# Filler matmuls on the tensor engine between the waits of the attention phase, written into PSUM banks between two uses

A Trainium2 kernel in raw Bass, reviewed for correctness before it was run.

## The reference

~~~python
import numpy as np
import jax
import jax.numpy as jnp
def _softmax(x, axis=-1):
    return jax.nn.softmax(x, axis=axis)
def _gelu(x):
    return jax.nn.gelu(x, approximate=True)
def _silu(x):
    return jax.nn.silu(x)
def _sigmoid(x):
    return jax.nn.sigmoid(x)
def _layernorm(x, axis=-1, eps=1e-05):
    m = jnp.mean(x, axis=axis, keepdims=True)
    v = jnp.var(x, axis=axis, keepdims=True)
    return (x - m) / jnp.sqrt(v + eps)
def _scatter_add(tgt, idx, src, axis=0):
    return tgt.at[idx].add(src)
def _segment_sum(src, seg, n):
    return jax.ops.segment_sum(src, seg, n)
kernel_name = 'mk_flamingo_gated_d1_seqx_r8_f01f62'
def setup_inputs(seed: int=0):
    np.random.seed(seed)
    _w = jnp.asarray
    def _rec_inputs():
        import jax
        import jax.numpy as jnp
        _rk = jax.random.key(seed)
        x = -0.000125 + 0.9999 * jax.random.normal(jax.random.fold_in(_rk, 1), (4, 256, 256), jnp.float32)
        _lenS = 256 - jax.random.randint(jax.random.fold_in(_rk, 7), (4,), 0, max(1, 256 // 4) + 1, jnp.int32)
        _lenS2 = 256 - jax.random.randint(jax.random.fold_in(_rk, 8), (4,), 0, max(1, 256 // 4) + 1, jnp.int32)
        fside_BxS2xS2_0 = -3.05549e-07 + 0.0199987 * jax.random.normal(jax.random.fold_in(_rk, 11), (4, 256, 256), jnp.float32)
        _ctx_1024P = jax.random.normal(jax.random.fold_in(_rk, 12), (4, 16, 128), jnp.float32)
        _ctx_1024c = jax.random.dirichlet(jax.random.fold_in(_rk, 512), 0.3 * jnp.ones((16,), jnp.float32), (4, 256))
        _ctx_1024t = jnp.einsum('bsk,bkd->bsd', _ctx_1024c, _ctx_1024P)
        _ctx_1024t = _ctx_1024t * jax.lax.rsqrt(jnp.mean(jnp.square(_ctx_1024t)) + 1e-12) * 0.953939
        ctx_1024 = 6.82029e-06 + 0.0200006 * (_ctx_1024t + 0.3 * jax.random.normal(jax.random.fold_in(_rk, 612), (4, 256, 128), jnp.float32))
        _g = jax.random.normal(jax.random.fold_in(_rk, 9001), (2, 1), jnp.float32)
        _g = jnp.sign(_g) * jnp.maximum(jnp.abs(_g), 1.0) + (_g == 0) * 1.0
        g_xattn = _g[0]
        g_ffn = _g[1]
        return (x, fside_BxS2xS2_0, ctx_1024, g_xattn, g_ffn)
    x, fside_BxS2xS2_0, ctx_1024, g_xattn, g_ffn = _rec_inputs()
    def _L0_xattn_setup():
        import jax, jax.numpy as jnp
        import numpy as np
        EPS = 1e-06
        QMAX = 127.0
        def _smooth_quant_linear(x, w):
            amax_x = jnp.max(jnp.abs(x), axis=0)
            amax_w = jnp.max(jnp.abs(w), axis=0)
            s = jnp.sqrt(jnp.maximum(amax_x, EPS) / jnp.maximum(amax_w, EPS))
            s = jnp.maximum(s, EPS)
            xs = x / s
            ws = w * s
            x_scale = jnp.maximum(jnp.max(jnp.abs(xs), axis=-1, keepdims=True), EPS) / QMAX
            w_scale = jnp.maximum(jnp.max(jnp.abs(ws), axis=-1, keepdims=True), EPS) / QMAX
            x_q = jnp.clip(jnp.round(xs / x_scale), -QMAX, QMAX)
            w_q = jnp.clip(jnp.round(ws / w_scale), -QMAX, QMAX)
            return x_q @ w_q.T * x_scale * w_scale.T
        def _expert_forward(xe, guw, dw):
            h = _smooth_quant_linear(xe, guw)
            gate, up = jnp.split(h, 2, axis=-1)
            a = jax.nn.silu(gate) * up
            return _smooth_quant_linear(a, dw)
        key = jax.random.key(seed)
        k1, k2, k3 = jax.random.split(key, 3)
        E, T, D, I = (8, 256, 256, 128)
        x = jax.random.normal(k1, (E, T, D), dtype=jnp.float32)
        gate_up_weight = jax.random.normal(k2, (E, 2 * I, D), dtype=jnp.float32) * 0.02
        down_weight = jax.random.normal(k3, (E, D, I), dtype=jnp.float32) * 0.02
        return {'x': x, 'gate_up_weight': gate_up_weight, 'down_weight': down_weight}
    _L0_xattn_all = _L0_xattn_setup()
    _L0_xattn_in = {k: v for k, v in _L0_xattn_all.items() if k in ()}
    del _L0_xattn_all
    def _L0_ffn_setup():
        import jax, jax.numpy as jnp
        import numpy as np
        B, S, H, I, E, K, R = (4, 128, 256, 896, 8, 2, 64)
        SCALING = 16.0 / 64.0
        key = jax.random.key(seed)
        ks = jax.random.split(key, 14)
        rn = lambda k, shape, sc: jax.random.normal(k, shape, jnp.float32) * sc
        x = rn(ks[0], (B, S, H), 1.0)
        expert_wealth = jnp.full((E,), 100.0, jnp.float32)
        conf_W = rn(ks[1], (E, H), 0.02)
        conf_b = ((jnp.arange(E) - E / 2.0) * 0.1).astype(jnp.float32)
        base_gate = rn(ks[2], (H, I), H ** (-0.5))
        base_up = rn(ks[3], (H, I), H ** (-0.5))
        base_down = rn(ks[4], (I, H), I ** (-0.5))
        gate_A = rn(ks[5], (E, H, R), H ** (-0.5))
        gate_B = rn(ks[6], (E, R, I), 0.01)
        up_A = rn(ks[7], (E, H, R), H ** (-0.5))
        up_B = rn(ks[8], (E, R, I), 0.01)
        down_A = rn(ks[9], (E, I, R), I ** (-0.5))
        down_B = rn(ks[10], (E, R, H), 0.01)
        return {'hidden_states': x, 'expert_wealth': expert_wealth, 'conf_W': conf_W, 'conf_b': conf_b, 'base_gate': base_gate, 'base_up': base_up, 'base_down': base_down, 'gate_A': gate_A, 'gate_B': gate_B, 'up_A': up_A, 'up_B': up_B, 'down_A': down_A, 'down_B': down_B}
    _L0_ffn_all = _L0_ffn_setup()
    _L0_ffn_in = {k: v for k, v in _L0_ffn_all.items() if k in ('expert_wealth', 'conf_W', 'conf_b', 'base_gate', 'base_up', 'base_down', 'gate_A', 'gate_B', 'up_A', 'up_B', 'down_A', 'down_B')}
    del _L0_ffn_all
    return {'x': x, 'fside_BxS2xS2_0': fside_BxS2xS2_0, 'ctx_1024': ctx_1024, 'g_xattn': g_xattn, 'g_ffn': g_ffn, 'L0_ffn_expert_wealth': _L0_ffn_in['expert_wealth'], 'L0_ffn_conf_W': _L0_ffn_in['conf_W'], 'L0_ffn_conf_b': _L0_ffn_in['conf_b'], 'L0_ffn_base_gate': _L0_ffn_in['base_gate'], 'L0_ffn_base_up': _L0_ffn_in['base_up'], 'L0_ffn_base_down': _L0_ffn_in['base_down'], 'L0_ffn_gate_A': _L0_ffn_in['gate_A'], 'L0_ffn_gate_B': _L0_ffn_in['gate_B'], 'L0_ffn_up_A': _L0_ffn_in['up_A'], 'L0_ffn_up_B': _L0_ffn_in['up_B'], 'L0_ffn_down_A': _L0_ffn_in['down_A'], 'L0_ffn_down_B': _L0_ffn_in['down_B']}
def reference(x, fside_BxS2xS2_0, ctx_1024, g_xattn, g_ffn, L0_ffn_expert_wealth, L0_ffn_conf_W, L0_ffn_conf_b, L0_ffn_base_gate, L0_ffn_base_up, L0_ffn_base_down, L0_ffn_gate_A, L0_ffn_gate_B, L0_ffn_up_A, L0_ffn_up_B, L0_ffn_down_A, L0_ffn_down_B):
    import jax
    import jax.numpy as jnp
    def _L0_xattn_ref(x, gate_up_weight, down_weight):
        import jax, jax.numpy as jnp
        import numpy as np
        EPS = 1e-06
        QMAX = 127.0
        def _smooth_quant_linear(x, w):
            amax_x = jnp.max(jnp.abs(x), axis=0)
            amax_w = jnp.max(jnp.abs(w), axis=0)
            s = jnp.sqrt(jnp.maximum(amax_x, EPS) / jnp.maximum(amax_w, EPS))
            s = jnp.maximum(s, EPS)
            xs = x / s
            ws = w * s
            x_scale = jnp.maximum(jnp.max(jnp.abs(xs), axis=-1, keepdims=True), EPS) / QMAX
            w_scale = jnp.maximum(jnp.max(jnp.abs(ws), axis=-1, keepdims=True), EPS) / QMAX
            x_q = jnp.clip(jnp.round(xs / x_scale), -QMAX, QMAX)
            w_q = jnp.clip(jnp.round(ws / w_scale), -QMAX, QMAX)
            return x_q @ w_q.T * x_scale * w_scale.T
        def _expert_forward(xe, guw, dw):
            h = _smooth_quant_linear(xe, guw)
            gate, up = jnp.split(h, 2, axis=-1)
            a = jax.nn.silu(gate) * up
            return _smooth_quant_linear(a, dw)
        return jax.vmap(_expert_forward)(x, gate_up_weight, down_weight)
    def _L0_ffn_ref(hidden_states, expert_wealth, conf_W, conf_b, base_gate, base_up, base_down, gate_A, gate_B, up_A, up_B, down_A, down_B):
        import jax, jax.numpy as jnp
        import numpy as np
        B, S, H, I, E, K, R = (4, 128, 256, 896, 8, 2, 64)
        SCALING = 16.0 / 64.0
        x = hidden_states
        conf = jax.nn.sigmoid(jnp.einsum('bsh,eh->bse', x, conf_W) + conf_b)
        bids = conf * expert_wealth
        top_bids, sel = jax.lax.top_k(bids, K)
        routing = jax.nn.softmax(top_bids, axis=-1)
        base_g = jnp.einsum('bsh,hi->bsi', x, base_gate)
        base_u = jnp.einsum('bsh,hi->bsi', x, base_up)
        out = jnp.zeros_like(x)
        for e in range(E):
            g = base_g + x @ gate_A[e] @ gate_B[e] * SCALING
            u = base_u + x @ up_A[e] @ up_B[e] * SCALING
            h = jax.nn.silu(g) * u
            oe = h @ base_down + h @ down_A[e] @ down_B[e] * SCALING
            we = jnp.sum(routing * (sel == e), axis=-1)
            out = out + we[..., None] * oe
        return out
    x = x + jnp.tanh(g_xattn[0]) * _L0_xattn_ref(_layernorm(x, axis=-1), fside_BxS2xS2_0, ctx_1024)
    x = x + jnp.tanh(g_ffn[0]) * _L0_ffn_ref(_layernorm(x, axis=-1), L0_ffn_expert_wealth, L0_ffn_conf_W, L0_ffn_conf_b, L0_ffn_base_gate, L0_ffn_base_up, L0_ffn_base_down, L0_ffn_gate_A, L0_ffn_gate_B, L0_ffn_up_A, L0_ffn_up_B, L0_ffn_down_A, L0_ffn_down_B)
    return x
_drawn_inputs = setup_inputs
def setup_inputs(seed=0):
    import zlib
    import numpy as np
    out = dict(_drawn_inputs(seed))
    spreads = {'L0_ffn_expert_wealth': (100.0, 0.6)}
    factors = {'fside_BxS2xS2_0': 5.904,
     'ctx_1024': 5.792,
     'L0_ffn_conf_W': 7.166,
     'L0_ffn_conf_b': 4.886,
     'L0_ffn_gate_A': 5.682,
     'L0_ffn_gate_B': 5.668,
     'L0_ffn_up_A': 5.858,
     'L0_ffn_up_B': 5.821,
     'L0_ffn_down_A': 5.927,
     'L0_ffn_down_B': 5.881}
    for name, (base, spread) in spreads.items():
        noise = np.random.default_rng([zlib.crc32(name.encode()), seed]).standard_normal(out[name].shape)
        drawn = base * np.exp(spread * noise) if base else spread * noise
        out[name] = jnp.asarray(drawn.astype(out[name].dtype))
    for name, factor in factors.items():
        out[name] = (out[name] * factor).astype(out[name].dtype)
    return out
~~~

## The kernel before

This version passed the check below.

Parts that the change does not touch are left out, as marked.

~~~python
from contextlib import ExitStack
import concourse.bass as bass
from concourse import mybir
ALU = mybir.AluOpType
ACT = mybir.ActivationFunctionType
F32 = mybir.dt.float32
F32R = mybir.dt.float32r
I32 = mybir.dt.int32
U32 = mybir.dt.uint32
BF16 = mybir.dt.bfloat16
AX_X = mybir.AxisListType.X
P = 128
EPS = 1e-6
LN_EPS = 1e-5
QMAX = 127.0
ROUND = 1.5 * 2.0 ** 23
BIG = 3.0e38
GE = 2
def pair_tiles(pairs, groups):
    return (pairs + groups * (P - 1)) // P
def products_of(m):
    def split_product(outs, hi, lo, whi, wlo, first, last):
        n = len(outs)
        for i in range(n):
            m.matmul(outs[i], hi, whi[i], start=first, stop=False, skip_group_check=True)
        for i in range(n):
            m.matmul(outs[i], hi, wlo[i], start=False, stop=False, skip_group_check=True)
        for i in range(n):
            ins = m.matmul(outs[i], lo, whi[i], start=False, stop=last, skip_group_check=True)
        return ins
    return split_product
def build(nc, x, fside, ctxw, g_xattn, g_ffn, wealth, conf_W, conf_b,
          base_gate, base_up, base_down, gate_A, gate_B, up_A, up_B, down_A, down_B, xn, gun, yg, out):
    NB, S, H = x.shape
    I2 = ctxw.shape[2]
    E, _, R = gate_A.shape
    I = base_gate.shape[1]
    ER = E * R
    SCALING = 16.0 / 64.0
    TB = S // P
    NT = NB * TB
    HC, EC, IC = H // P, ER // P, I // P
    IH = I // 2
    K = 2
    NG = K * NT
    PAIRS = NG * P
    G = E // GE
    GR = GE * R
    PT = pair_tiles(PAIRS, G)
# ... lines 50 to 53 left out
    with stack:
        def sem(name):
            return stack.enter_context(nc.semaphore(name))
        def sb(name, shape, dt=F32, scope=stack):
            return scope.enter_context(nc.sbuf_tensor(name, shape, dt))
        def ps(name, shape, dt=F32, scope=stack):
            return scope.enter_context(nc.psum_tensor(name, shape, dt))
        xs_all = sb("x_resid", [P, NT, H])
        ident = sb("ident", [P, P])
        identb = sb("identb", [P, P], BF16)
        stage1 = ExitStack()
        with stage1:
# ... lines 66 to 79 left out
        RING, RW = 6, 512
# ... lines 81 to 194 left out
        with psum:
            A = [ps(f"bank{i}", [P, 512], F32, psum) for i in range(8)]
# ... lines 197 to 208 left out
        s_whi, s_wlo = sem("s_whi"), sem("s_wlo")
        s_wT, s_cT, s_wamax, s_camax = sem("s_wT"), sem("s_cT"), sem("s_wamax"), sem("s_camax")
        s_var, s_rstd, s_xn = sem("s_var"), sem("s_rstd"), sem("s_xn")
        s_xT1, s_xamax, s_ratio, s_srs, s_bc = sem("s_xT1"), sem("s_xamax"), sem("s_ratio"), sem("s_srs"), sem("s_bc")
        s_smooth, s_inv1, s_tx, s_tw = sem("s_smooth"), sem("s_inv1"), sem("s_tx"), sem("s_tw")
        s_txT, s_twT, s_qx, s_qw = sem("s_txT"), sem("s_twT"), sem("s_qx"), sem("s_qw")
        s_mm1, s_wbc, s_wrow, s_deq1, s_sg, s_a = sem("s_mm1"), sem("s_wbc"), sem("s_wrow"), sem("s_deq1"), sem("s_sg"), sem("s_a")
        s_aT, s_aamax, s_ratio2, s_srs2, s_bc2 = sem("s_aT"), sem("s_aamax"), sem("s_ratio2"), sem("s_srs2"), sem("s_bc2")
        s_smooth2, s_inv2, s_sc2g, s_gate = sem("s_smooth2"), sem("s_inv2"), sem("s_sc2g"), sem("s_gate")
        s_t2, s_t2T, s_q2T, s_mm2, s_cbc, s_crow = sem("s_t2"), sem("s_t2T"), sem("s_q2T"), sem("s_mm2"), sem("s_cbc"), sem("s_crow")
        s_deq2, s_x1 = sem("s_deq2"), sem("s_x1")
        s_bg, s_bu, s_bgc, s_buc = sem("s_bg"), sem("s_bu"), sem("s_bgc"), sem("s_buc")
# ... lines 221 to 260 left out
        CH_A = len(chunks)
# ... lines 262 to 264 left out
        CH_DA = len(chunks)
# ... lines 266 to 270 left out
        CH_U = len(chunks)
        for g in range(G):
            add_rows(up_B[GE * g:GE * (g + 1)].rearrange("e r i -> (e r) i"), WBu_hi[:, g, :], WBu_lo[:, g, :])
        CH_B = len(chunks)
# ... lines 275 to 281 left out
        NCH = len(chunks)
# ... lines 283 to 285 left out
        PRE = NT - 2
# ... lines 287 to 289 left out
        def base_bank(t, gu):
            return pU if t >= TB and gu else pG
        def alpha(b):
            return A[2 * b]
        def beta(b):
            return A[2 * b + 1]
        def dequantised(b):
# ... lines 297 to 324 left out
        def _(pool):
# ... lines 326 to 331 left out
            pool.wait_ge(s_ident, 1)
            g.tensor_copy(identb[:, :], ident[:, :]).then_inc(s_identb, 1)
            g.memset(before[:, :], 1.0).then_inc(s_before0, 1)
            pool.wait_ge(s_before0, 1)
# ... lines 336 to 359 left out
            lo_done = [0]
            def lo(count):
                for _ in range(count):
                    split_lo(lo_done[0])
                    lo_done[0] += 1
            def deviations(b, wide, made, root, rooted):
                ts = slice(TB * b, TB * (b + 1))
                pool.wait_ge(made, b + 1)
                g.tensor_tensor(root[:, ts], wide[:, ts], half[:, 0, 0:TB], ALU.pow).then_inc(rooted, 1)
            def deviations1(b):
                deviations(b, spread, s_var, rstd, s_rstd)
            def deviations2(b):
                deviations(b, spread2, s_var2, rstd2, s_rstd2)
            def roots1(b):
                pool.wait_ge(s_ratio, b + 1)
                g.tensor_tensor(s_rs[:, b], tmp8[:, b, :].unsqueeze(1).to_broadcast([P, 2, HC]), half[:, :, :], ALU.pow).then_inc(s_srs, 1)
            def gated(b):
                pool.wait_ge(s_sg, b + 1)
                hq = dequantised(b)
                g.tensor_tensor(q2[:, b, 0:2, :], hq[:, :, 0:I2], hq[:, :, I2:2 * I2], ALU.mult).then_inc(s_a, 1)
            def roots2(b):
                pool.wait_ge(s_ratio2, b + 1)
                g.tensor_tensor(s_rs2[:, b], tmp4[:, b:b + 1].to_broadcast([P, 2]), half[:, :, 0], ALU.pow).then_inc(s_srs2, 1)
            pool.wait_ge(s_half, 2)
            deviations1(0)
# ... lines 385 to 456 left out
        def _(act):
# ... lines 458 to 461 left out
            a.dma_start(cW[:, :], conf_W).then_inc(d_small, 16)
            a.dma_start(rows[:, 0, :], conf_b.rearrange("(a e) -> a e", a=1).to_broadcast([P, E])).then_inc(d_small, 16)
            a.dma_start(rows[:, 1, :], wealth.rearrange("(a e) -> a e", a=1).to_broadcast([P, E])).then_inc(d_small, 16)
            a.dma_start(gin[:, 0:1], g_xattn.rearrange("(a e) -> a e", a=1).to_broadcast([P, 1])).then_inc(d_small, 16)
            a.dma_start(gin[:, 1:2], g_ffn.rearrange("(a e) -> a e", a=1).to_broadcast([P, 1])).then_inc(d_small, 16)
            def split(count, end=CH_1):
                for _ in range(count):
                    if done[0] >= end:
                        break
# ... lines 471 to 492 left out
            def integers_x(b):
                act.wait_ge(s_txT, b + 1)
                a.activation(qT[:, b, 0].rearrange("p c s -> p (c s)"), alpha(b)[:, :], ACT.Identity, bias=rounder[:, 1:2]).then_inc(s_qx, 1)
            def integers_w(b):
                act.wait_ge(s_twT, b + 1)
                a.activation(qT[:, b, 1].rearrange("p c s -> p (c s)"), beta(b)[:, :], ACT.Identity, bias=rounder[:, 1:2]).then_inc(s_qw, 1)
            def scales_w(b):
                act.wait_ge(s_wbc, b + 1)
                a.copy(row_scales(b), beta(b)[:, 0:S]).then_inc(s_wrow, 1)
            def silu1(b):
                act.wait_ge(s_deq1, b + 1)
# ... lines 504 to 510 left out
            def integers2(b):
                act.wait_ge(s_t2T, b + 1)
                a.activation(rows_T(b).rearrange("p a s -> p (a s)"), alpha(b)[:, :], ACT.Identity, bias=rounder[:, 1:2]).then_inc(s_q2T, 1)
            def scales_c(b):
                act.wait_ge(s_cbc, b + 1)
                a.copy(row_scales(b), alpha(b)[:, 0:S]).then_inc(s_crow, 1)
            def x2_hi(b):
                act.wait_ge(s_x2Tp, b + 1)
                a.dma_start(xn[b * S:(b + 1) * S, :].rearrange("(t p) h -> p t h", p=P), q1[:, 0:2, b, :]).then_inc(d_xn, 16)
                a.copy(x2T_hi[:, b].rearrange("p c s -> p (c s)"), alpha(b)[:, :]).then_inc(s_x2hi, 1)
            def conf_rows(b):
                act.wait_ge(s_confT, b + 1)
                a.copy(confT[:, b, :], beta(b)[0:E, 0:S]).then_inc(s_confTc, 1)
            def base_out(t):
                for gu in range(2):
# ... lines 526 to 666 left out
            def z_hi(j, first=False):
# ... lines 668 to 670 left out
                a.copy(zT_hi[:, :], pX[:, 0:P]).then_inc(s_zhi, 1)
            def tile(j, back2=True, back3=True, last=False):
                g = group(j - 1)
                h_hi(j - 1, not back2)
# ... lines 675 to 683 left out
            x_hi(0)
            xa_hi(0, first=True)
            a.activation(warm[:, :], gates[:, 0:1], ACT.Silu).then_inc(s_warm, 1)
            x_hi(1)
# ... lines 688 to 694 left out
            with act.Fori(3, PT - 1) as j:
                tile(j)
            tile(PT - 1, last=True)
            g = group(PT - 1)
            h_hi(PT - 1)
# ... lines 700 to 709 left out
        def _(dve):
# ... lines 711 to 717 left out
            def weights_amax(b):
                dve.wait_ge(s_wT, b + 1)
                v.tensor_reduce(amx_w[:, b, :, 0], alpha(b)[:, :].rearrange("p (c s) -> p c s", c=HC), AX_X, ALU.max,
                                apply_absolute_value=True).then_inc(s_wamax, 1)
                dve.wait_ge(s_wamax, b + 1)
                link(v.tensor_reduce(rcp_w[:, b, :], amx_w[:, b, :, :], AX_X, ALU.max))
                link(v.reciprocal(rcp_w[:, b, :], rcp_w[:, b, :]))
            def context_amax(b):
                dve.wait_ge(s_cT, b + 1)
                c = beta(b)[:, S + 8:S + 9]
                link(v.tensor_reduce(c, beta(b)[:, 0:S], AX_X, ALU.max, apply_absolute_value=True))
                link(v.tensor_scalar(c, c, EPS, None, ALU.max))
                v.reciprocal(rcp_c[:, b:b + 1], c).then_inc(s_camax, 1)
            def statistics(b, raw_, out_, wide, made):
                ts = range(TB * b, TB * (b + 1))
                for t in ts:
# ... lines 734 to 738 left out
                mine = out_[:, TB * b:TB * (b + 1), :]
                v.tensor_reduce(wide[:, TB * b:TB * (b + 1)], mine[:, :, 1:3], AX_X, ALU.add).then_inc(made, 1)
            def stats1(b):
                dve.wait_ge(d_x[b], 16)
# ... lines 743 to 756 left out
            def rows_amax(b):
                dve.wait_ge(s_xT1, b + 1)
                x_ = beta(b)[:, S + 16:S + 16 + HC]
                v.tensor_reduce(x_, alpha(b)[:, :].rearrange("p (c s) -> p c s", c=HC), AX_X, ALU.max,
                                apply_absolute_value=True).then_inc(s_xamax, 1)
                dve.wait_ge(s_xamax, b + 1)
                link(v.scalar_tensor_tensor(out=x_, in0=x_, scalar=EPS, in1=rcp_w[:, b, :], op0=ALU.max, op1=ALU.mult))
                v.tensor_scalar(tmp8[:, b, :], x_, EPS * EPS, None, ALU.max).then_inc(s_ratio, 1)
# ... lines 765 to 767 left out
            def smooth1(b):
# ... lines 769 to 771 left out
                for w in range(2):
                    qv = q1[:, 2 * w:2 * w + 2, b, :]
                    v.tensor_tensor(qv, qv, beta(b)[:, w * H:(w + 1) * H].unsqueeze(1).to_broadcast([P, 2, H]), ALU.mult).then_inc(s_smooth, 1)
                dve.wait_ge(s_smooth, 2 * b + 2)
                am = beta(b)[:, 0:4]
                link(v.tensor_reduce(am, q1[:, :, b, :], AX_X, ALU.max, apply_absolute_value=True))
                scales(am, inv1[:, b, :], sc1[:, b, :], s_inv1)
            def dequantise1(b):
                dve.wait_ge(s_mm1, b + 1)
                dve.wait_ge(s_wrow, b + 1)
                for j in range(TB):
                    ins = v.scalar_tensor_tensor(out=dequantised(b)[:, j, :], in0=alpha(b)[:, j * S:(j + 1) * S],
                                                 scalar=sc1[:, b, j:j + 1], in1=row_scales(b), op0=ALU.mult, op1=ALU.mult)
                ins.then_inc(s_deq1, 1)
            def gated_amax(b):
                dve.wait_ge(s_aT, b + 1)
                dve.wait_ge(s_camax, b + 1)
                a_ = alpha(b)[:, S:S + 1]
                v.tensor_reduce(a_, alpha(b)[:, 0:S], AX_X, ALU.max, apply_absolute_value=True).then_inc(s_aamax, 1)
                dve.wait_ge(s_aamax, b + 1)
                link(v.tensor_scalar(a_, a_, EPS, rcp_c[:, b:b + 1], ALU.max, ALU.mult))
                v.tensor_scalar(tmp4[:, b:b + 1], a_, EPS * EPS, None, ALU.max).then_inc(s_ratio2, 1)
            def smooth2(b):
                dve.wait_ge(s_bc2, b + 1)
                dve.wait_ge(d_c, 16 * NB)
                q2v = q2[:, b].rearrange("p (w j) q -> p w j q", w=2)
                v.tensor_tensor(q2v, q2v, beta(b)[:, 0:2 * I2].rearrange("p (w q) -> p w q", w=2).unsqueeze(2).to_broadcast([P, 2, 2, I2]),
                                ALU.mult).then_inc(s_smooth2, 1)
                dve.wait_ge(s_smooth2, b + 1)
                am = beta(b)[:, 0:4]
                link(v.tensor_reduce(am, q2[:, b], AX_X, ALU.max, apply_absolute_value=True))
                scales(am, inv2[:, b, :], sc2[:, b, :], s_inv2)
                if b == 0:
# ... lines 805 to 807 left out
            def dequantise2(b):
                dve.wait_ge(s_mm2, b + 1)
                dve.wait_ge(s_crow, b + 1)
                dve.wait_ge(s_sc2g, b + 1)
                for j in range(TB):
                    ins = v.scalar_tensor_tensor(out=dequantised(b)[:, j, :], in0=beta(b)[:, j * H:(j + 1) * H],
                                                 scalar=sc2g[:, b, j:j + 1], in1=row_scales(b), op0=ALU.mult, op1=ALU.mult)
                ins.then_inc(s_deq2, 1)
# ... lines 816 to 819 left out
            def x2_lo(b):
                dve.wait_ge(s_x2hi, b + 1)
                v.tensor_tensor(x2T_lo[:, b].rearrange("p c s -> p (c s)"), alpha(b)[:, :],
                                x2T_hi[:, b].rearrange("p c s -> p (c s)"), ALU.subtract).then_inc(s_x2lo, 1)
            def logit_weights():
                dve.wait_ge(s_cWTp, 1)
                pc = beta(0)[:, 0:HC * E].rearrange("p (c e) -> p c e", c=HC)
                link(v.tensor_copy(cWT_hi[:, :, :], pc))
                v.tensor_tensor(cWT_lo[:, :, :], pc, cWT_hi[:, :, :], ALU.subtract).then_inc(s_cWT, 1)
# ... lines 829 to 886 left out
            def row(r):
                return rows[:, r, :].unsqueeze(1).to_broadcast([P, NT, E])
            def per_tile(ap):
                return ap.unsqueeze(2).to_broadcast([P, NT, E])
            dve.wait_ge(s_conf, 1)
            dve.wait_ge(d_small, 80)
            v.tensor_tensor(bids[:, :, :], A[4][:, 0:NT * E].rearrange("p (t e) -> p t e", t=NT), row(0), ALU.add).then_inc(s_logit, 1)
            dve.wait_ge(s_sig, 1)
            dve.wait_ge(s_tiebreak, E)
            tiebreak_b = tiebreak[:, :].unsqueeze(1).to_broadcast([P, NT, E])
            link(v.tensor_tensor(bids[:, :, :], bids[:, :, :], row(1), ALU.mult))
            for k in range(K):
# ... lines 899 to 918 left out
            CNT = NG * G
# ... lines 920 to 927 left out
            link(v.tensor_tensor(start_g[:, :], ends, tiles_g[:, :], ALU.subtract))
            link(v.scalar_tensor_tensor(out=place[:, :, :], in0=start_g[:, :].unsqueeze(1).to_broadcast([P, NG, G]), scalar=float(P),
                                        in1=A[7][:, 0:CNT].rearrange("p (g e) -> p g e", g=NG), op0=ALU.mult, op1=ALU.add))
            link(v.tensor_tensor(place[:, :, :], place[:, :, :], gp[:, :, :], ALU.mult))
            link(v.tensor_reduce(placef[:, :], place[:, :, :], AX_X, ALU.add))
            floor_of(ptile[:, :], placef[:, :], 0.0)
            link(v.scalar_tensor_tensor(out=prow[:, :], in0=ptile[:, :], scalar=-float(P), in1=placef[:, :], op0=ALU.mult, op1=ALU.add))
            v.tensor_tensor(atrow[:, :, :], prow[:, :].unsqueeze(2).to_broadcast([P, NG, P]),
                            fcol[:, :].unsqueeze(1).to_broadcast([P, NG, P]), ALU.is_equal).then_inc(s_atrow, 1)
            link(v.tensor_tensor(attile[:, :, :], ptile[:, :].unsqueeze(2).to_broadcast([P, NG, PT]),
                                 fcol[:, 0:PT].unsqueeze(1).to_broadcast([P, NG, PT]), ALU.is_equal))
            v.tensor_tensor(attrib[:, :, 0, :], attile[:, :, :], fcol[:, 0:NG].unsqueeze(2).to_broadcast([P, NG, PT]), ALU.mult)
            v.tensor_scalar(attrib[:, :, 1, :], attile[:, :, :], frow[:, :], None, ALU.mult)
            v.tensor_tensor(attrib[:, :, 2, :], attile[:, :, :], par[:, :].unsqueeze(2).to_broadcast([P, NG, PT]), ALU.mult)
            v.tensor_copy(attrib[:, :, 3, :], attile[:, :, :]).then_inc(s_attrib, 1)
            link(v.tensor_tensor(past[:, :, :], fcol[0:1, 0:PT].unsqueeze(2).to_broadcast([1, PT, G]),
                                 ends[0:1].unsqueeze(1).to_broadcast([1, PT, G]), ALU.is_ge))
            link(v.tensor_reduce(gidf[:, :], past[:, :, :], AX_X, ALU.add))
            link(v.tensor_scalar(gidf[:, :], gidf[:, :], float(G - 1), None, ALU.min))
# ... lines 947 to 967 left out
            def mask_of(j, a):
                m_ = mask[:, j, :] if isinstance(j, int) else mask[:, bass.ds(j, 1), :].rearrange("p a e -> p (a e)")
                if a == 1:
                    return m_.unsqueeze(2).to_broadcast([P, GE, R])
                return m_.unsqueeze(1).unsqueeze(3).to_broadcast([P, a, GE, R])
            def xa_mask(j, first=False):
                dve.wait_ge(s_A, j + 1)
# ... lines 975 to 1013 left out
                                hT_hi[:, :, :].rearrange("p c q -> p (c q)"), ALU.subtract).then_inc(s_hlo, 1)
            def z_lo(j):
                dve.wait_ge(s_zhi, j + 1)
                v.tensor_tensor(zT_lo[:, :], pX[:, 0:P], zT_hi[:, :], ALU.subtract).then_inc(s_zlo, 1)
            def y_copy(j, first=False):
                dve.wait_ge(s_y, j + 1)
                if not first:
                    dve.wait_ge(d_y, 16 * j)
                v.tensor_copy(yb[:, :], pY[:, 0:H]).then_inc(s_yc, 1)
            def tile(j, slot, back2=True, back3=True, last=False):
                if back2:
                    z_lo(j - 2)
                h_lo(j - 1)
                if back2:
                    y_copy(j - 2, not back3)
                g_add(j, slot)
                if not last:
                    x_lo(j + 1)
                u_add(j, slot)
                h_mul(j)
                if not last:
                    xa_mask(j + 1)
                    xa_lo(j + 1)
                z_mask(j - 1, not back2)
            x_lo(0)
            xa_mask(0, True)
            xa_lo(0)
            x_lo(1)
            for i in range(2):
                dve.wait_ge(d_bn[i], 16 * NT // 2)
            g_add(0, 0, True)
            xa_mask(1)
            u_add(0, 0, True)
            xa_lo(1)
            h_mul(0)
            tile(1, 1, back2=False)
            tile(2, 0, back3=False)
            tile(3, 1)
            with dve.Fori(4, PT - 2, 2) as j:
                tile(j, 0)
                tile(j + 1, 1)
            tile(PT - 1, (PT - 1) % 2, last=True)
            z_lo(PT - 2)
            h_lo(PT - 1)
            y_copy(PT - 2)
            z_mask(PT - 1)
            z_lo(PT - 1)
            y_copy(PT - 1)
            for b in range(NB):
                dve.wait_ge(d_rows[b][0], 16)
                for t in range(TB * b, TB * (b + 1)):
                    v.scalar_tensor_tensor(out=xs_all[:, t, :], in0=yr[:, 0, t, :], scalar=share[:, 0, t:t + 1],
                                           in1=xs_all[:, t, :], op0=ALU.mult, op1=ALU.add).then_inc(s_out1, 1)
                if b % 2:
                    dve.wait_ge(d_rows[b][1], 16)
                    for t in range(TB * b, TB * (b + 1)):
                        dve.wait_ge(s_out1, t + 1)
                        ins = v.scalar_tensor_tensor(out=xs_all[:, t, :], in0=yr[:, 1, t, :], scalar=share[:, 1, t:t + 1],
                                                     in1=xs_all[:, t, :], op0=ALU.mult, op1=ALU.add)
                    ins.then_inc(s_sum[b], 1)
        @block.tensor
        def _(pe):
            m = nc.tensor
            pe.wait_ge(s_ident, 1)
            pe.wait_ge(s_identb, 1)
            def columns_over_rows(bank, at, columns):
                for i, column in enumerate(columns):
                    ins = m.matmul(bank[:, at + i * P:at + (i + 1) * P], column.to_broadcast([P, P]), ident[:, :], start=True, stop=True)
                return ins
            def blocks_T(bank, rows_):
                for c in range(HC):
                    for j in range(TB):
                        ins = m.transpose(bank[:, c * S + j * P:c * S + (j + 1) * P], rows_[:, j, c * P:(c + 1) * P], ident[:, :])
                return ins
            def weights_T(b):
                pe.wait_ge(d_w[b], 16)
                blocks_T(alpha(b), q1[:, 2:4, b, :]).then_inc(s_wT, 1)
            def context_T(b):
                pe.wait_ge(d_c, 16 * NB)
                for j in range(TB):
                    ins = m.transpose(beta(b)[:, j * P:(j + 1) * P], q2[:, b, 2 + j, :], ident[:, :])
                ins.then_inc(s_cT, 1)
            def rows_x_T(b):
                pe.wait_ge(s_xn, b + 1)
                pe.wait_ge(s_wamax, b + 1)
                blocks_T(alpha(b), q1[:, 0:2, b, :]).then_inc(s_xT1, 1)
            def factors1(b):
                pe.wait_ge(s_srs, b + 1)
                pe.wait_ge(s_camax, b + 1)
                columns_over_rows(beta(b), 0, [s_rs[:, b, w, c:c + 1] for w in range(2) for c in range(HC)]).then_inc(s_bc, 1)
            def scaled_x_T(b):
                pe.wait_ge(s_tx, b + 1)
                pe.wait_ge(s_xamax, b + 1)
                blocks_T(alpha(b), q1[:, 0:2, b, :]).then_inc(s_txT, 1)
            def scaled_w_T(b):
                pe.wait_ge(s_tw, b + 1)
                pe.wait_ge(s_smooth, 2 * b + 2)
                blocks_T(beta(b), q1[:, 2:4, b, :]).then_inc(s_twT, 1)
            def products1(b):
                pe.wait_ge(s_qx, b + 1)
                pe.wait_ge(s_qw, b + 1)
                for j in range(TB):
                    for c in range(HC):
                        ins = m.matmul(alpha(b)[:, j * S:(j + 1) * S], qT[:, b, 0, c, j * P:(j + 1) * P], qT[:, b, 1, c, :],
                                       start=(c == 0), stop=(c == HC - 1))
                ins.then_inc(s_mm1, 1)
            def scales_w(b):
                pe.wait_ge(s_inv1, b + 1)
                pe.wait_ge(s_qw, b + 1)
                columns_over_rows(beta(b), 0, [sc1[:, b, 2 + j:3 + j] for j in range(TB)]).then_inc(s_wbc, 1)
            def gated_T(b):
                pe.wait_ge(s_a, b + 1)
                pe.wait_ge(s_deq1, b + 1)
                for j in range(TB):
                    ins = m.transpose(alpha(b)[:, j * P:(j + 1) * P], q2[:, b, j, :], ident[:, :])
                ins.then_inc(s_aT, 1)
            def factors2(b):
                pe.wait_ge(s_srs2, b + 1)
                pe.wait_ge(s_wrow, b + 1)
                columns_over_rows(beta(b), 0, [s_rs2[:, b, w:w + 1] for w in range(2)]).then_inc(s_bc2, 1)
            def scaled2_T(b):
                pe.wait_ge(s_t2, b + 1)
                pe.wait_ge(s_aamax, b + 1)
                for i in range(4):
                    ins = m.transpose(alpha(b)[:, i * P:(i + 1) * P], q2[:, b, i, :], ident[:, :])
                ins.then_inc(s_t2T, 1)
            def products2(b):
                pe.wait_ge(s_q2T, b + 1)
                pe.wait_ge(s_smooth2, b + 1)
                for j in range(TB):
                    ins = m.matmul(beta(b)[:, j * H:(j + 1) * H], rows_T(b)[:, 0, j * P:(j + 1) * P], rows_T(b)[:, 1, :],
                                   start=True, stop=True)
                ins.then_inc(s_mm2, 1)
            def scales_c(b):
                pe.wait_ge(s_inv2, b + 1)
                pe.wait_ge(s_q2T, b + 1)
                columns_over_rows(alpha(b), 0, [sc2[:, b, 2 + j:3 + j] for j in range(2)]).then_inc(s_cbc, 1)
            def x2_T(b):
                pe.wait_ge(s_x2, b + 1)
                pe.wait_ge(s_crow, b + 1)
                blocks_T(alpha(b), q1[:, 0:2, b, :]).then_inc(s_x2Tp, 1)
            def logit_weights_T():
                pe.wait_ge(d_small, 80)
                pe.wait_ge(s_deq2, 1)
                for c in range(HC):
                    ins = m.transpose(beta(0)[:, c * E:(c + 1) * E], cW[:, c * P:(c + 1) * P], ident[0:E, 0:E])
                ins.then_inc(s_cWTp, 1)
            split_product = products_of(m)
            def logits(b):
                pe.wait_ge(s_x2lo, b + 1)
                pe.wait_ge(s_deq2, b + 1)
                if b == 0:
                    pe.wait_ge(s_cWT, 1)
                for c in range(HC):
                    ins = split_product([beta(b)[0:E, 0:S]], cWT_hi[:, c, :], cWT_lo[:, c, :],
                                        [x2T_hi[:, b, c, :]], [x2T_lo[:, b, c, :]], c == 0, c == HC - 1)
                ins.then_inc(s_confT, 1)
            def base_product(pp, gu, c, x_hi, x_lo, last):
                return split_product([pp[:, i, 0:IH] for i in range(2)], x_hi, x_lo,
                                     [Wbase_hi[:, gu, c, i * IH:(i + 1) * IH] for i in range(2)],
                                     [Wbase_lo[:, gu, c, i * IH:(i + 1) * IH] for i in range(2)], c == 0, last)
            def base_half(t, gu):
                b, q = t // TB, slice((t % TB) * P, (t % TB + 1) * P)
                made = (s_bg, s_bu)[gu]
                if t < TB:
                    pe.wait_ge(s_confTc, 1)
                    if gu:
                        pe.wait_ge(s_bgc, t + 1)
                    elif t:
                        pe.wait_ge(s_buc, t)
                elif gu == 0:
                    if t == TB:
                        pe.wait_ge(s_buc, t)
                    pe.wait_ge(s_bgc, t)
                else:
                    if t == TB:
                        pe.wait_ge(s_confTc, 2)
                    pe.wait_ge(s_buc, t)
                if t % TB == 0 and gu == 0:
                    pe.wait_ge(s_x2lo, b + 1)
                for c in range(HC):
                    if t == 0:
                        pe.wait_ge(s_wlo, 2 * (gu * HC + c + 1))
                    ins = base_product(base_bank(t, gu), gu, c, x2T_hi[:, b, c, q], x2T_lo[:, b, c, q], c == HC - 1)
                ins.then_inc(made, 1)
            def base(t):
                base_half(t, 0)
                base_half(t, 1)
            weights_T(0)
            weights_T(1)
            weights_T(2)
            rows_x_T(0)
            weights_T(3)
            context_T(0)
            context_T(1)
            context_T(2)
            rows_x_T(1)
            context_T(3)
            factors1(0)
            factors1(1)
            rows_x_T(2)
            scaled_w_T(0)
            scaled_x_T(0)
            scales_w(0)
            products1(0)
            scaled_x_T(1)
            factors1(2)
            scaled_w_T(1)
            products1(1)
            gated_T(0)
            scales_w(1)
            rows_x_T(3)
            factors2(0)
            scaled_x_T(2)
            scaled_w_T(2)
            gated_T(1)
            products1(2)
            scales_w(2)
            factors1(3)
            scaled2_T(0)
            factors2(1)
            scales_c(0)
            products2(0)
            scaled_w_T(3)
            scaled_x_T(3)
            logit_weights_T()
            scaled2_T(1)
            scales_w(3)
            scales_c(1)
            products2(1)
            gated_T(2)
            products1(3)
            x2_T(0)
            factors2(2)
            logits(0)
            gated_T(3)
            base_half(0, 0)
            x2_T(1)
            factors2(3)
            scaled2_T(2)
            base_half(0, 1)
            logits(1)
            scales_c(2)
            products2(2)
            scaled2_T(3)
            base_half(1, 0)
            scales_c(3)
            products2(3)
            base_half(1, 1)
            x2_T(2)
            base_half(2, 0)
            logits(2)
            x2_T(3)
            base_half(2, 1)
            logits(3)
            pe.wait_ge(s_confTc, NB)
            pe.wait_ge(s_x2lo, 3)
            for t in range(NT):
                q = (t % TB) * P
                ins = m.transpose(A[4][:, t * E:(t + 1) * E], confT[:, t // TB, q:q + P], ident[0:E, 0:E])
            ins.then_inc(s_conf, 1)
            base_half(3, 0)
            base_half(3, 1)
            pe.wait_ge(s_pickb, 1)
            pe.wait_ge(s_before, 2)
            pe.wait_ge(s_onesb, 1)
            CNT = NG * G
            pf = pickb[:, :, :].rearrange("p g e -> p (g e)")
            m.matmul(A[7][:, 0:CNT], beforeb[:, :], pf, start=True, stop=True)
            for d in range(1, NG):
                m.matmul(A[7][:, d * G:CNT], onesb[:, :], pf[:, 0:CNT - d * G], start=False, stop=True, skip_group_check=True)
            for g in range(NG):
                ins = m.matmul(A[7][:, CNT:CNT + G], onesb[:, :], pickb[:, g, :], start=False, stop=(g == NG - 1), skip_group_check=True)
            ins.then_inc(s_rank, 1)
            base(4)
            base(5)
            base_half(6, 0)
            pe.wait_ge(s_atrow, 1)
            pe.wait_ge(s_attrib, 1)
            for g in range(NG):
                ins = m.matmul(A[6][:, 0:4 * PT], atrow[:, g, :], attrib[:, g].rearrange("p a j -> p (a j)"),
                               start=(g == 0), stop=(g == NG - 1))
            ins.then_inc(s_sorted, 1)
            base_half(6, 1)
            base(7)
            pe.wait_ge(s_plan, 1)
            def group(j):
                src = gid[0:1, j:j + 1] if isinstance(j, int) else gid[0:1, bass.ds(j, 1)]
                return pe.value_load(src, min_val=0, max_val=G - 1)
            def x_T(j):
                pe.wait_ge(d_xin, 16 * (j + 1))
                for c in range(HC):
                    ins = m.transpose(pX[:, c * P:(c + 1) * P], xin[:, c * P:(c + 1) * P], ident[:, :])
                ins.then_inc(s_xT, 1)
            def project_A(j, e):
                pe.wait_ge(s_xlo, j + 1)
                for c in range(HC):
                    wsl = [w[:, c, :, bass.ds(e, 1), :].rearrange("p a g r -> p a (g r)") for w in (WA_hi, WA_lo)]
                    ins = split_product([pX[:, H:2 * H].rearrange("p (a r) -> p a r", a=2)], xT_hi[:, c, :], xT_lo[:, c, :],
# ... lines 1313 to 1319 left out
            def expand_B(j, gu, halves_, e, first=False):
# ... lines 1321 to 1328 left out
                for i in halves_:
                    wsl = [w[gu][:, bass.ds(e, 1), i * IH:(i + 1) * IH].rearrange("p a w -> p (a w)") for w in (WB_hi, WB_lo)]
                    ins = split_product([pp[:, i, 0:IH]], xaT_hi[:, gu, :], xaT_lo[:, gu, :], [wsl[0]], [wsl[1]], not first, True)
                if i == 1:
                    ins.then_inc((s_g, s_u)[gu], 1)
# ... lines 1334 to 1357 left out
            def down_B_products(j, e):
                pe.wait_ge(s_zlo, j + 1)
                wsl = [w[:, bass.ds(e, 1), :].rearrange("p a w -> p (a w)") for w in (WdB_hi, WdB_lo)]
                split_product([pY[:, 0:H]], zT_hi[:, :], zT_lo[:, :], [wsl[0]], [wsl[1]], False, True).then_inc(s_y, 1)
            def tile(j, back2=True, last=False):
                e = group(j)
                expand_B(j, 0, (0,), e)
# ... lines 1365 to 1394 left out
            e = group(0)
            expand_B(0, 0, (0, 1), e, first=True)
            project_A(1, group(1))
            expand_B(0, 1, (0, 1), e, True)
            xa_T(1)
            h_T(0, True)
            tile(1, back2=False)
            tile(2)
            tile(3)
            with pe.Fori(4, PT - 2, 2) as j:
                tile(j)
                tile(j + 1)
            tile(PT - 1, last=True)
            z_T(PT - 2)
            down_B_products(PT - 2, group(PT - 2))
# ... lines 1410 to 1412 left out
_INS = ['x', 'fside_BxS2xS2_0', 'ctx_1024', 'g_xattn', 'g_ffn', 'L0_ffn_expert_wealth', 'L0_ffn_conf_W', 'L0_ffn_conf_b',
        'L0_ffn_base_gate', 'L0_ffn_base_up', 'L0_ffn_base_down', 'L0_ffn_gate_A', 'L0_ffn_gate_B', 'L0_ffn_up_A',
        'L0_ffn_up_B', 'L0_ffn_down_A', 'L0_ffn_down_B']
def kernel(**inputs):
# ... lines 1417 to 1422 left out
    for name in _INS:
        a = _np.ascontiguousarray(inputs[name])
        arrays[f"in_{name}_dram"] = a
        args.append(nc.dram_tensor(f"in_{name}_dram", a.shape, _mybir.dt.from_np(a.dtype), kind="ExternalInput").ap())
# ... lines 1427 to 1429 left out
    for name, rows, cols in (("normed", tokens, shape[2]), ("base_products", tokens, 2 * inputs['L0_ffn_base_gate'].shape[1]),
                             ("results", pairs + 128 * tiles, shape[2])):
        args.append(nc.dram_tensor(name, [rows, cols], _mybir.dt.float32, kind="Internal").ap())
    args.append(nc.dram_tensor("out_0_dram", shape, _mybir.dt.from_np(_np.dtype('float32')), kind="ExternalOutput").ap())
# ... lines 1434 to 1437 left out
~~~

## The change

The tensor engine idles at several points of the attention phase while other engines prepare its next operands, and its clock gate then drops to half rate. The change adds `idle_products`, a short run of bf16 identity matmuls whose results nobody reads, at five such points to keep the array busy. Each run goes into a bank whose earlier contents have been consumed and which the next real product overwrites with `start=True`. Waits are moved or added so that each run starts once its bank is free.

~~~diff
--- before.py
+++ after.py
@@ -1075,8 +1075,12 @@
         def _(pe):
             m = nc.tensor
             pe.wait_ge(s_ident, 1)
             pe.wait_ge(s_identb, 1)
+            def idle_products(bank, count):
+                wide = identb[:, :].unsqueeze(1).to_broadcast([P, 4, P])
+                for _ in range(count):
+                    m.matmul(bank[:, :].rearrange("p (a q) -> p a q", a=4), identb[:, :], wide, start=True, stop=True)
             def columns_over_rows(bank, at, columns):
                 for i, column in enumerate(columns):
                     ins = m.matmul(bank[:, at + i * P:at + (i + 1) * P], column.to_broadcast([P, P]), ident[:, :], start=True, stop=True)
                 return ins
@@ -1097,10 +1101,12 @@
                 pe.wait_ge(s_xn, b + 1)
                 pe.wait_ge(s_wamax, b + 1)
                 blocks_T(alpha(b), q1[:, 0:2, b, :]).then_inc(s_xT1, 1)
             def factors1(b):
+                pe.wait_ge(s_camax, b + 1)
+                if b == 0:
+                    idle_products(beta(0), 8)
                 pe.wait_ge(s_srs, b + 1)
-                pe.wait_ge(s_camax, b + 1)
                 columns_over_rows(beta(b), 0, [s_rs[:, b, w, c:c + 1] for w in range(2) for c in range(HC)]).then_inc(s_bc, 1)
             def scaled_x_T(b):
                 pe.wait_ge(s_tx, b + 1)
                 pe.wait_ge(s_xamax, b + 1)
@@ -1110,8 +1116,10 @@
                 pe.wait_ge(s_smooth, 2 * b + 2)
                 blocks_T(beta(b), q1[:, 2:4, b, :]).then_inc(s_twT, 1)
             def products1(b):
                 pe.wait_ge(s_qx, b + 1)
+                if b == 1:
+                    idle_products(alpha(1), 5)
                 pe.wait_ge(s_qw, b + 1)
                 for j in range(TB):
                     for c in range(HC):
                         ins = m.matmul(alpha(b)[:, j * S:(j + 1) * S], qT[:, b, 0, c, j * P:(j + 1) * P], qT[:, b, 1, c, :],
@@ -1233,8 +1241,10 @@
             scaled2_T(0)
             factors2(1)
             scales_c(0)
             products2(0)
+            pe.wait_ge(s_xamax, 4)
+            idle_products(alpha(3), 6)
             scaled_w_T(3)
             scaled_x_T(3)
             logit_weights_T()
             scaled2_T(1)
@@ -1242,9 +1252,13 @@
             scales_c(1)
             products2(1)
             gated_T(2)
             products1(3)
+            pe.wait_ge(s_crow, 1)
+            idle_products(alpha(0), 4)
             x2_T(0)
+            pe.wait_ge(s_wrow, 3)
+            idle_products(beta(2), 4)
             factors2(2)
             logits(0)
             gated_T(3)
             base_half(0, 0)
~~~

## The check

The check is the build for the chip, then a run in the instruction-level simulator with its race detector on. The run must end, and the outputs must be finite and agree with the reference within bounds. The ways it can end:

A. it passes
B. a data race: two accesses to the same memory (SBUF, PSUM or DRAM) that nothing orders, a PSUM bank conflict among them
C. a semaphore race: a wait that different increments can meet, or an increment or clear that is not ordered with a wait and can change what the wait sees
D. deadlock or hang: instructions wait on each other for ever, whether the build finds the cycle, the simulator stops, or the run times out
E. NaN or inf turns up in an output or on the way
F. wrong values: finite, but they differ from the reference by more than the check allows
G. a read of memory that was never written or still holds another tile's data, or an access out of bounds
H. the build refuses the kernel: no space, an operand or instruction that the hardware rules do not allow, or a check of the builder such as low-precision accumulation
I. the chip stops the program with an error

## The review, before the run

**Form of the new matmul.** Both operands are `identb`, bf16 and ordered by `pe.wait_ge(s_identb, 1)`. The moving operand is [128, 4, 128] with a zero step. The output is 512 fp32 columns, exactly one bank. `start=True, stop=True` leaves no open group, and all values are finite. Later transposes and products in these banks begin fresh, so nothing accumulates onto the filler. Safe.

**Semaphores and progress.** `idle_products` increments nothing. Each added wait repeats a condition that PE already needs nearby:
- `s_xamax` 4 is implied by `factors1(3)`, which runs earlier.
- `s_crow` 1 is also awaited by `x2_T(0)`.
- `s_wrow` 3 is also awaited by `factors2(2)`.
- `factors1` only swaps its two waits.

No new cycle and no changed count.

**alpha(1), five products.** The previous contents come from `scaled_x_T(1)`, read by ACT in `integers_x(1)`, which raises `s_qx` to 2. The next writer is `products1(1)` on PE. `integers_w(1)` reads beta(1), another bank. Safe.

**alpha(3), six products.** `rows_amax(3)` reads alpha(3) only in its first reduce, which increments `s_xamax`. Its remaining operations use beta(3). The next writer is `scaled_x_T(3)`. Safe.

**alpha(0), four products.** The last reader is ACT's `a.copy(row_scales(b), alpha(b)[:, 0:S])`, which increments `s_crow`. `dequantise2(0)` and `logit_weights` use beta(0). Safe.

**beta(2), four products.** ACT's `scales_w(2)` is the last reader and increments `s_wrow`. The `am` scratch was finished before `s_inv1`, and `gated_amax(2)` keeps its scratch in alpha(2). Safe.

**beta(0), eight products: the place that deserves the least trust.** The filler now runs after `pe.wait_ge(s_camax, b + 1)` and before `pe.wait_ge(s_srs, b + 1)`. It writes columns 0 to 511.

`s_camax` covers `context_amax(0)`: columns 0:256 and scratch column 264. It is not the only DVE use of this bank. `rows_amax(0)` holds `x_ = beta(b)[:, S + 16:S + 16 + HC]`, columns 272 and 273. A reduce writes `x_`, a `scalar_tensor_tensor` rewrites it, and the `tensor_scalar` into `tmp8` that increments `s_ratio` reads it.

The old code was covered because both waits preceded any write: `s_ratio` leads to Pool's `roots1`, which leads to `s_srs`. The filler precedes that wait. If DVE runs `context_amax(0)` before `rows_amax(0)`, nothing visible orders the filler against `x_`. The filler would then overwrite the row maxima and also collide in the bank. The Trainium skill's PSUM page says a collision counts per bank and 32-partition quadrant, whatever the columns.

The DVE call order is not shown, so it must be inferred:
- PE issues `rows_x_T(0)` before `context_T(0)`. `rows_amax(0)` waits only for `s_xT1`, so if it ran first it would touch beta(0) unordered with `context_T(0)` writing the same bank. The earlier version passed a detector that includes bank conflicts. That favours `context_amax(0)` first.
- Eight 512-column products take about 3.4 µs cold, by the tensor-engine page's N/1.2 rule. Such a run is useful only if `s_srs` arrives well after `s_camax`. That again fits `rows_amax(0)` coming later.

Some things could still save it. DVE may run `rows_amax(0)` before `context_amax(0)`, so that `s_camax` covers it by program order. Or the producer of `s_xn` 2, which PE awaited in `rows_x_T(1)`, may be a DVE instruction that follows `rows_amax(0)`. Neither is visible. Waiting for `s_ratio` 1 before the filler would close the gap.

**Numerics.** If the ordering holds, results are unchanged. If not, corrupted `x_` would alter the smoothing factors, but the race report should come first.

Chances: A 0.38, B 0.55, C 0.01, D 0.01, E 0.01, F 0.02, G 0.01, H 0.01, I 0.00

Forecast: B

## The result

The version failed with a data race.

~~~text
PsumBankConflict: PSUM bank conflict (core 0): PE WRITE(bank1) and the earlier DVE WRITE(bank1) both use PSUM bank 1, partitions 0-31, and nothing orders them: the earlier instruction is DVE instruction #30 and engine PE is only synchronized with DVE instructions through #29. Two engines may not access one 2048-byte PSUM bank within the same 32-partition quadrant at the same time, reads included and whether or not their bytes overlap (here partitions 0-127 on DVE and 0-127 on PE): the bank is one single-ported RAM per partition and the hardware does not arbitrate. On trn2 the NEFF runs to completion and NRT reports TRAINIUM_NC_ERROR_TYPE_PSUM_COLLISION (NRT_EXEC_COMPLETED_WITH_ERR, code 1004), a colliding read can return corrupted data and a colliding Activation or DVE write is mostly dropped; measured for every pairing of a PE write, an Activation read or write and a DVE read or write in one block, clean across quadrants and across banks. Order the two with a semaphore wait, or put them on different banks. (neuron-cc's scheduler fences such pairs, in a pass concourse does not run; Tile serializes the accesses to each PSUM bank.)
Prior Instruction I-1101 : DVE TensorReduce wait:S[s_xT1]>=1 out=[dt.float32@bank1_set+272:[[512, 128], [1, 2]]] in=[dt.float32@bank0_set:[[512, 128], [256, 2], [1, 256]]] op=AluOpType.max axis=AxisListType.X apply_absolute_value=True  update:S[s_xamax]++1
Current Instruction I-1786 :  PE Matmult wait:S[s_camax]>=1 out=[dt.float32@bank1_set:[[512, 128], [1, 512]]] in=[dt.bfloat16@identb_set:[[128, 128], [0, 4], [1, 128]], dt.bfloat16@identb_set:[[128, 128], [1, 128]]] start_tensor_calc=True stop_tensor_calc=True tile_size=(128, 128) tile_position=(0, 0) 
~~~

## The repair

A later version passed the same check. Against the failing version:

~~~diff
--- before.py
+++ after.py
@@ -1096,22 +1096,20 @@
                 pe.wait_ge(d_c, 16 * NB)
                 for j in range(TB):
                     ins = m.transpose(beta(b)[:, j * P:(j + 1) * P], q2[:, b, 2 + j, :], ident[:, :])
                 ins.then_inc(s_cT, 1)
             def rows_x_T(b):
                 pe.wait_ge(s_xn, b + 1)
                 pe.wait_ge(s_wamax, b + 1)
                 blocks_T(alpha(b), q1[:, 0:2, b, :]).then_inc(s_xT1, 1)
             def factors1(b):
+                pe.wait_ge(s_srs, b + 1)
                 pe.wait_ge(s_camax, b + 1)
-                if b == 0:
-                    idle_products(beta(0), 8)
-                pe.wait_ge(s_srs, b + 1)
                 columns_over_rows(beta(b), 0, [s_rs[:, b, w, c:c + 1] for w in range(2) for c in range(HC)]).then_inc(s_bc, 1)
             def scaled_x_T(b):
                 pe.wait_ge(s_tx, b + 1)
                 pe.wait_ge(s_xamax, b + 1)
                 blocks_T(alpha(b), q1[:, 0:2, b, :]).then_inc(s_txT, 1)
             def scaled_w_T(b):
                 pe.wait_ge(s_tw, b + 1)
                 pe.wait_ge(s_smooth, 2 * b + 2)
                 blocks_T(beta(b), q1[:, 2:4, b, :]).then_inc(s_twT, 1)
@@ -1211,18 +1209,20 @@
             weights_T(1)
             weights_T(2)
             rows_x_T(0)
             weights_T(3)
             context_T(0)
             context_T(1)
             context_T(2)
             rows_x_T(1)
             context_T(3)
+            pe.wait_ge(s_wamax, 3)
+            idle_products(alpha(2), 8)
             factors1(0)
             factors1(1)
             rows_x_T(2)
             scaled_w_T(0)
             scaled_x_T(0)
             scales_w(0)
             products1(0)
             scaled_x_T(1)
             factors1(2)
~~~

## Which parts matter

Each of these was run through the same check:

- only the part of the repair at lines 1105 to 1108 (from `pe.wait_ge(s_camax, b + 1)`) of the failing version: passed the check
- only the part of the repair at lines 1220 to 1220 (from `factors1(0)`) of the failing version: failed with a data race, as before

## Why

**The fault.** In `factors1` the change put the filler between two waits: first `pe.wait_ge(s_camax, b + 1)`, then `idle_products(beta(0), 8)`, and only then `pe.wait_ge(s_srs, b + 1)`. Each filler matmul writes all 512 fp32 columns of beta(0), which is bank 1. `s_camax` shows that `context_amax(0)` has finished with that bank. It says nothing of `rows_amax(0)`, which also uses it.

`rows_amax(0)` keeps its row maxima in `x_ = beta(b)[:, S + 16:S + 16 + HC]`. With S = 256 and HC = 2 these are columns 272 and 273.

The message matches these lines term by term:
- The prior instruction is a DVE `TensorReduce` that waits `S[s_xT1]>=1`, reads bank 0, writes two columns at `bank1_set+272` and updates `s_xamax`. That is the first reduce of `rows_amax(0)`.
- The current instruction is a PE `Matmult` that waits `S[s_camax]>=1`, reads `identb` twice and writes 512 columns of bank 1. That is the first filler product in `factors1(0)`.
- "engine PE is only synchronized with DVE instructions through #29" while the reduce is #30. So on DVE the reduce comes after everything PE had waited for at that point, the increment of `s_camax` included.

Nothing therefore stops the filler from writing bank 1 while the reduce writes its maxima. The two later instructions of `rows_amax(0)` that use `x_` follow in DVE order, so the filler is not ordered after them either.

**Why the version before was clean.** Its PE writes at this point all came after both waits. The last reader of `x_`, the `tensor_scalar` into `tmp8`, increments `s_ratio`. Pool's `roots1` waits for `s_ratio` and increments `s_srs`. The wait on `s_srs` was thus the order between `rows_amax(0)` and the next PE write to beta(0). The filler was placed ahead of that wait.

**The repair.** The part at lines 1105 to 1108 deletes the filler from `factors1` and restores the old wait order. Run alone, it passed, so these lines remove the fault. They cure it: in `factors1(0)` PE again writes beta(0) only after the chain through `s_ratio` and `s_srs`. Deleting the filler is what counts. With it gone, every write in `factors1` follows both waits, and their order should not matter (the order alone was not run).

The part at line 1220 adds `pe.wait_ge(s_wamax, 3)` and eight products into alpha(2). Run alone it failed as before, since the filler in beta(0) was still there. It has nothing to do with the cure and only gives the filler a new home. That home is free. `weights_amax(2)` reads alpha(2) in the one reduce that increments `s_wamax`, and the next writer, `rows_x_T(2)`, is on PE. The full repair, which contains it, passed.

The other four filler runs (alpha(1), alpha(3), alpha(0), beta(2)) are unchanged in the passing versions, so the check has nothing against them.

**Alternative, not run.** The filler could stay in beta(0) behind an added `pe.wait_ge(s_ratio, 1)`. That would give up the part of the idle time that lies before `s_ratio`; how much that is was not measured.

**Not settled.** The message does not say what DVE instruction #29 is. It may be the reciprocal that increments `s_camax` or another instruction PE had waited for. The DVE call order is in left-out lines. Neither changes the cause. What values the failing version would have produced was not run.

## On a chip

Yes, it could do harm: the PSUM page of the Trainium skill measures that two engines on one bank and quadrant at once raise `PSUM_COLLISION`, that a colliding DVE write is mostly dropped and that colliding reads mostly return wrong data. By the code the bytes overlap as well, so a filler product landing between the reduce and its readers would replace the row maxima with identity values even without a same-cycle collision. Whether the two meet in time on a chip is not shown.

## The review in hindsight

The review named the failing place, the right letter and the mechanism. The step that decided it was looking for DVE uses of beta(0) beyond the one `s_camax` covers: "It is not the only DVE use of this bank." It then followed `s_ratio` through `roots1` to `s_srs` and saw that the filler stood ahead of that wait.

There is one real flaw. The review kept open that "DVE may run `rows_amax(0)` before `context_amax(0)`", although its own argument had all but closed this. In that order, by the code shown, the reduce into beta(0) would have been unordered against `context_T(0)` in the version that passed. Of the waits in the code shown between `rows_x_T(0)` and `context_T(0)` on PE, only `d_w[3]` and `d_c` appear, and neither comes from `rows_amax(0)`. The 0.38 for a pass was therefore generous. The other way out that it named, through `s_xn`, depended on left-out lines and was fairly kept open. The message closes both: PE was synchronized through #29 and the reduce is #30.

## What to carry to other kernels

When a write is added or moved ahead of a wait, list every access to that bank since its last ordered use, small scratch columns included, and find for each the wait that orders it. A wait on a semaphore that one consumer raises does not cover another consumer of the same bank on the same engine if that one runs later in its order. Swapping two waits with nothing between them moves no write ahead of either; an instruction put between them loses the protection of the second. PSUM has to be guarded by bank and 32-partition quadrant, so a full-bank filler conflicts with another engine's two-column scratch in the same bank and quadrants when nothing orders the two.
